# A change to a kernel

A Trainium2 kernel in raw Bass. Each change is traced through the code before it is run; then its result is given, and at the end why.

## The inputs

The reference program's inputs, by name, type and shape:

~~~text
x: float32 [2, 2048, 512]
ctx_1024: float32 [2, 154, 512]
mask_Bx1xSxS2_ff0: float32 [2, 1, 2048, 154]
L0_xattn_wq: float32 [512, 16, 32]
L0_xattn_wk: float32 [512, 16, 32]
L0_xattn_wv: float32 [512, 16, 32]
L0_xattn_wo: float32 [16, 32, 512]
L0_ffn_weight: float32 [512, 512]
L0_ffn_bias: float32 [512]
L0_ffn_so_conv_w: float32 [128, 4]
L0_ffn_so_conv_b: float32 [128]
L0_ffn_so_gamma: float32 [128]
L0_ffn_so_beta: float32 [128]
L0_ffn_so_lin_w: float32 [512, 128]
L0_ffn_so_lin_b: float32 [512]
L0_ffn_si_conv_w: float32 [128, 4]
L0_ffn_si_conv_b: float32 [128]
L0_ffn_si_gamma: float32 [128]
L0_ffn_si_beta: float32 [128]
L0_ffn_si_lin_w: float32 [512, 128]
L0_ffn_si_lin_b: float32 [512]
L1_xattn_W_Q: float32 [512, 512]
L1_xattn_b_Q: float32 [512]
L1_xattn_W_K: float32 [512, 512]
L1_xattn_b_K: float32 [512]
L1_xattn_W_V: float32 [512, 512]
L1_xattn_b_V: float32 [512]
L1_xattn_W_O: float32 [512, 512]
L1_xattn_b_O: float32 [512]
L1_ffn_gate_w: float32 [8, 512]
L1_ffn_w_gate: float32 [8, 256, 512]
L1_ffn_w_up: float32 [8, 256, 512]
L1_ffn_w_down: float32 [8, 512, 256]
~~~

## The kernel

This version passes the check below. Parts that the changes do not touch are left out, as marked.

~~~python
from contextlib import ExitStack
import concourse.bass as bass
from concourse import mybir
F32 = mybir.dt.float32
F32R = mybir.dt.float32r
I32 = mybir.dt.int32
U32 = mybir.dt.uint32
ACT = mybir.ActivationFunctionType
ALU = mybir.AluOpType
AX = mybir.AxisListType
P = 128
D = 512
C = D // P
B = 2
S = 2048
N = B * S
TILES = N // P
GT = 4
GW = GT * P
GROUPS = TILES // GT
GPB = GROUPS // B
H = 16
DH = D // H
QUADS = H // 4
KEYS = 154
KA = 128
KB = 32
KB0 = KEYS - KB
DUP = KA - KB0
QK = 4 * (KA + KB)
EPS = 1e-5
K_TOP = 32
E = 8
I = 256
SLOT_TILES = TILES + E - 1
GONE = -3.0e38
ATT = dict(a_bn=4, a_mv=4, a_ve=1, a_rs=1, a_xn=4, a_tp=4, a_te=4, a_qh=4, qm_done=24, qm_free=24, a_red=20, a_mx=1,
# ... lines 38 to 44 stand in the diff
            si_cw, si_cb, si_g, si_be, si_lw, si_lb, wq1, bq1, wk1, bk1, wv1, bv1, wo1, bo1, gate_w, w_in, w_down, out):
    xs_dram = nc.dram_tensor("sorted_tokens", (SLOT_TILES * P, D), F32, kind="Internal").ap()
    ys_dram = nc.dram_tensor("sorted_outputs", (SLOT_TILES * P, D), F32, kind="Internal").ap()
    x_tiles = x.rearrange("b (t p) d -> p (b t) d", p=P)
    out_tiles = out.rearrange("b (t p) d -> p (b t) d", p=P)
    top = ExitStack()
    with top:
        sems = {}
        def sem(name):
            if name not in sems:
                sems[name] = top.enter_context(nc.semaphore(name))
            return sems[name]
        def at(table, name, group, k):
            return group * table[name] + k
        def scope():
            stack = ExitStack()
            def sb(name, shape, dt=F32):
                return stack.enter_context(nc.sbuf_tensor(name, shape, dt))
            return stack, sb
        bank = [top.enter_context(nc.psum_tensor(f"bank{i}", [P, D], F32)) for i in range(8)]
        def sb(name, shape, dt=F32):
            return top.enter_context(nc.sbuf_tensor(name, shape, dt))
        xr = sb("x_res", [P, TILES, D])
        ident = sb("ident", [P, P])
        zero = sb("zero", [P, C])
        zero_row = sb("zero_row", [P, D])
        bn = sb("bn", [P, GT, 6])
        mv = sb("mv", [P, GT, 2])
        ve = sb("ve", [P, GT])
        expo = sb("expo", [P, TILES])
        rs = sb("rs", [P, GT])
        bn_o = sb("bn_o", [P, GT, 6])
        mv_o = sb("mv_o", [P, GT, 2])
        mv_all = sb("mv_all", [P, TILES, 2])
        rs_all = sb("rs_all", [P, TILES])
        ve_all = sb("ve_all", [P, TILES])
        eps_c = sb("eps_c", [P, TILES])
        att, sb = scope()
        wq = sb("wq", [P, C, D])
# ... lines 84 to 99 left out
        xn = work.enter_context(nc.sbuf_tensor("xn", [P, GT, D], F32))
        xnT = work.enter_context(nc.sbuf_tensor("xnT", [P, C, GW], F32))
        qh = work.enter_context(nc.sbuf_tensor("qh", [P, C, GW], F32R))
        ql = work.enter_context(nc.sbuf_tensor("ql", [P, C, GW], F32R))
        lent = ExitStack()
        rc = lent.enter_context(nc.sbuf_tensor("rc", [P, GW], F32))
        rch = lent.enter_context(nc.sbuf_tensor("rch", [P, GW], F32R))
        rcl = lent.enter_context(nc.sbuf_tensor("rcl", [P, GW], F32R))
        lent.close()
        pr = work.enter_context(nc.sbuf_tensor("probs", [P, 10, GW], F32))
        attnT = xn
        mtmp = work.enter_context(nc.sbuf_tensor("mtmp", [P, 2, D], F32))
        mk_t = work.enter_context(nc.sbuf_tensor("mk_t", [P, GT, KEYS], F32))
        mk_a = work.enter_context(nc.sbuf_tensor("mk_a", [P, GW], F32))
        mk_b = work.enter_context(nc.sbuf_tensor("mk_b", [P, GW], F32))
        work.close()
        ctx_sb = work.enter_context(nc.sbuf_tensor("ctxT", [P, B, C, KEYS], F32))
        ctx_b = work.enter_context(nc.sbuf_tensor("ctx_b", [P, B, C, P], F32))
        wk = work.enter_context(nc.sbuf_tensor("wk", [P, C, D], F32))
        wv = work.enter_context(nc.sbuf_tensor("wv", [P, C, D], F32))
        bk = work.enter_context(nc.sbuf_tensor("bk", [P, C], F32))
        bks = work.enter_context(nc.sbuf_tensor("bks", [P, C], F32))
        bv = work.enter_context(nc.sbuf_tensor("bv", [P, D], F32))
        kf = work.enter_context(nc.sbuf_tensor("kf", [P, 2, KEYS], F32))
        work.close()
        att.close()
        ffn, sb = scope()
        xc = [sb("xc_so", [P, N]), sb("xc_si", [P, N])]
        gst = sb("gst", [P, 2, GROUPS, 6])
        gmv = sb("gmv", [P, 2, 2])
        gve = sb("gve", [P, 2])
        grs = sb("grs", [P, 2])
        gsc = sb("gsc", [P, 2])
        gbi = sb("gbi", [P, 2])
        gtm = sb("gtm", [P, 2])
        cw = sb("cw", [P, 2, 4])
        cb = sb("cb", [P, 2])
        gam = sb("gam", [P, 2])
        bet = sb("bet", [P, 2])
# ... lines 139 to 149 stand in the diff
        fnm = sb("fnm", [P, 2])
        fsum = sb("fsum", [P, 2])
        frc = sb("frc", [P, 2])
        selv = sb("selv", [P, 2, D])
        fxs = sb("fxs", [P, D])
        fxsT = sb("fxsT", [P, D])
        ftmp = sb("ftmp", [P, 2, D])
        fsm = sb("fsm", [P, 2, D])
        sxT = [fxT, sb("sxT", [P, C, GW])]
        ffn.close()
        moe, sb = scope()
        w_in_sb = sb("w_in", [P, E * C * 2 * I])
        w_dn_sb = sb("w_down", [P, E * 2 * D])
        gw = sb("gate_w", [P, C, E])
        mxn = sb("mxn", [P, GT, D])
        mxT = sb("mxT", [P, GT, D])
        below = sb("below", [P, TILES, E])
        cand = sb("cand", [P, TILES, E])
        cmp = sb("cmp", [P, SLOT_TILES, E - 1])
        tiles_f = sb("tiles_f", [P, E])
        start = sb("start", [P, E + 1])
        lgt = sb("lgt", [P, TILES, E])
        top_v = sb("top_v", [P, TILES])
        selx = sb("selx", [P, TILES])
        iota_e = sb("iota_e", [P, E])
        onehot = sb("onehot", [P, TILES, E])
        tri = sb("tri", [P, P])
        ones = sb("ones", [P, P])
        rank = sb("rank", [P, TILES, E])
        cnt = sb("cnt", [P, 2, TILES, E])
        own = sb("own", [P, TILES, E])
        tot = sb("tot", [P, E])
        toti = sb("toti", [P, E], I32)
        prod = sb("prod", [P, TILES, E])
        posf = sb("posf", [P, TILES])
        posi = sb("posi", [P, TILES], I32)
        slot_i = sb("slot_i", [P, SLOT_TILES])
        slot_e = sb("slot_e", [P, SLOT_TILES])
        slot_ei = sb("slot_ei", [P, SLOT_TILES], I32)
# ... lines 189 to 201 left out
        def pipelined(eng, layer, ahead, body):
            ahead(0, 0)
            with eng.Fori(0, GPB - 1) as i:
                body(i, 0, i + 1, 0)
            body(GPB - 1, 0, GPB, 1)
            with eng.Fori(0, GPB - 1) as i:
# ... lines 208 to 246 left out
        def hold(eng, name, value):
            eng.wait_ge(sem(name), value)
            eng.sem_inc(sem("held"), 1)
        def pool_att(pool, layer):
            def rstd(g, b):
                G = layer * GROUPS + g
                pool.wait_ge(sem("a_mv"), at(ATT, "a_mv", G, GT))
                pool.tensor_tensor(ve[:], mv[:, :, 1], eps_c[:, 0:GT], ALU.add).then_inc(sem("a_ve"), 1)
                pool.wait_ge(sem("a_ve"), at(ATT, "a_ve", G, 1))
                pool.tensor_tensor(rs[:], ve[:], expo[:, 0:GT], ALU.pow).then_inc(sem("a_rs"), 1)
                if layer == 1:
                    hold(pool, "a_xn", at(ATT, "a_xn", G, GT))
                    xg = xr[:, bass.ds(g * GT, GT), :]
                    pool.tensor_tensor(xg, xg, bo[:].unsqueeze(1).broadcast_to([P, GT, D]), ALU.add)\
                        .then_inc(sem("a_xb"), 1)
            def body(g, b, n, bn_):
                if n is not None:
# ... lines 264 to 267 left out
        def leave(eng, phase, last, value):
            eng.wait_ge(sem(last), value)
# ... lines 270 to 295 left out
        def act_kv(act, layer):
            scale = float(DH) ** -0.5
            if layer == 1:
                act.wait_ge(sem("bias_in"), 64)
                act.activation(bks[:], bk[:], ACT.Copy, scale=scale).then_inc(sem("bks"), 1)
                act.wait_ge(sem("bks"), 1)
            act.wait_ge(sem("zeroed"), layer * 7 + 7)
            for u in range(B * QUADS):
                bias = bks[:, u % QUADS:u % QUADS + 1] if layer == 1 else 0.0
# ... lines 305 to 307 left out
                act.activation(kf[:, u % 2, :], bank[u % 2][:, 0:KEYS], ACT.Identity, scale=scale, bias=bias)\
                    .then_inc(sem("kT_free"), 1)
                act.wait_ge(sem("kT_free"), U + 3)
                for rows, part, cols in diagonal(u):
                    hi = act.activation(kh[rows, u // QUADS, u % QUADS, cols], kf[rows, u % 2, part], ACT.Copy)
                hi.then_inc(sem("k_hi"), 1)
            act.sem_inc(sem("kv_over"), 1)
        def dve_kv(dve, layer):
# ... lines 316 to 326 left out
            for u in range(B * QUADS):
                U = layer * B * QUADS + u
                dve.wait_ge(sem("k_hi"), U + 1)
                for rows, part, cols in diagonal(u):
                    lo = dve.tensor_tensor(kl[rows, u // QUADS, u % QUADS, cols], kf[rows, u % 2, part],
                                           kh[rows, u // QUADS, u % QUADS, cols], ALU.subtract)
                lo.then_inc(sem("k_split"), 1)
            for b in range(B):
# ... lines 335 to 337 left out
                else:
                    dve.tensor_tensor(va[:, b, :], bank[4][:], bv[:], ALU.add).then_inc(sem("v_free"), 1)
                dve.wait_ge(sem("v_done"), layer * 4 + 2 * b + 2)
                for j in range(4):
                    rows = slice(KB * j, KB * j + KB)
                    dst = vb[rows, b, :, KB * j:KB * j + KB]
                    src = bank[5][rows, :].rearrange("p (q n) -> p q n", q=QUADS)[:, :, KB * j:KB * j + KB]
                    if layer == 0:
                        cp = dve.tensor_copy(dst, src)
                    else:
                        cp = dve.tensor_tensor(dst, src, bv[rows, :].rearrange("p (q n) -> p q n", q=QUADS)
                                               [:, :, KB * j:KB * j + KB], ALU.add)
# ... lines 350 to 367 left out
        def pe_att(pe, layer):
# ... lines 369 to 457 left out
            def project(g, n):
                G = layer * GROUPS + g
                for t in range(GT):
                    if t == 1 and n is not None:
# ... lines 462 to 475 left out
            def body(g, b, n, bn_):
# ... lines 477 to 479 left out
                if n is not None:
                    turn(n)
                for q in range(2):
                    if n is not None:
                        queries(n, q)
                    scores(g, b, q + 2)
                    if n is not None:
                        shifts(n, bn_, q)
                    values(g, b, q + 1)
                if n is not None:
                    queries(n, 2)
                values(g, b, 3)
                if n is not None:
# ... lines 493 to 498 left out
        def act_att(act, layer):
            def feature_major(g):
                G = layer * GROUPS + g
                for t in range(GT):
                    act.wait_ge(sem("a_tp"), at(ATT, "a_tp", G, t + 1))
                    act.activation(xnT[:, :, P * t:P * t + P], bank[t % 2][:].rearrange("p (c n) -> p c n", c=C),
                                   ACT.Copy).then_inc(sem("a_te"), 1)
            def high_queries(g, q):
                G = layer * GROUPS + g
                act.wait_ge(sem("qm_done"), at(ATT, "qm_done", G, 6 * q + 1))
                bias = bq[:, q:q + 1] if layer == 1 else zero[:, q:q + 1]
                act.activation(qh[:, q, :], qm(6 * q)[:], ACT.Identity, bias=bias).then_inc(sem("a_qh"), 1)
            def high_shift(g):
                G = layer * GROUPS + g
                act.wait_ge(sem("a_mt"), at(ATT, "a_mt", G, 1))
                act.activation(neg_max[0:H, :], bank[7][0:H, :], ACT.Copy, scale=-1.0).then_inc(sem("a_mh"), 1)
            def exps(g, q):
                G = layer * GROUPS + g
                for j in range(5):
                    u = 5 * q + j
                    slot = u % 10
                    if layer == 0:
                        act.wait_ge(sem("a_sm"), at(ATT, "a_sm", G, u + 3))
                        act.activation(pr[:, slot, :], pr[:, slot, :], ACT.Exp).then_inc(sem("p_done"), 1)
                    else:
                        act.wait_ge(sem("sc_done"), at(ATT, "sc_done", G, u + 1))
                        act.wait_ge(sem("pv_done"), at(ATT, "pv_done", G, q + 1))
                        act.activation(pr[:, slot, :], bank[4 + u % 2][:], ACT.Exp).then_inc(sem("p_done"), 1)
            def take_values(g, q):
                G = layer * GROUPS + g
                act.wait_ge(sem("pv_done"), at(ATT, "pv_done", G, q + 3))
                act.activation(attnT[:, q, :], bank[6][:], ACT.Copy).then_inc(sem("a_raw"), 1)
# ... lines 531 to 535 left out
            def body(g, b, n, bn_):
# ... lines 537 to 539 left out
                if n is not None:
                    feature_major(n)
                take_values(g, 0)
                for q in range(2):
                    if n is not None:
# ... lines 545 to 547 left out
                if n is not None:
# ... lines 549 to 551 left out
                act.activation(rch[:], rc[:], ACT.Copy).then_inc(sem("a_rh"), 1)
                if n is not None:
# ... lines 554 to 556 left out
        def dve_att(dve, layer):
            def stats(g):
# ... lines 559 to 563 left out
                for t in range(GT):
                    hold(dve, "a_bn", at(ATT, "a_bn", G, t + 1))
                    dve.bn_aggr(mv[:, t, :], bn[:, t, :]).then_inc(sem("a_mv"), 1)
            def normalise(g):
                G = layer * GROUPS + g
                hold(dve, "a_rs", at(ATT, "a_rs", G, 1))
                for t in range(GT):
                    dve.tensor_scalar(xn[:, t, :], tile_of(xr, g, t), mv[:, t, 0:1], rs[:, t:t + 1],
                                      ALU.subtract, ALU.mult).then_inc(sem("a_xn"), 1)
            def low_queries(g, q):
                G = layer * GROUPS + g
                dve.wait_ge(sem("a_qh"), at(ATT, "a_qh", G, q + 1))
                bias = bq[:, q:q + 1] if layer == 1 else zero[:, q:q + 1]
                dve.scalar_tensor_tensor(ql[:, q, :], qm(6 * q)[:], bias, qh[:, q, :], ALU.add, ALU.subtract)\
                    .then_inc(sem("qm_free"), 1)
            def maxima(g, q):
# ... lines 580 to 582 left out
                for t in range(GT + 1):
                    u = 6 * q + 1 + t
                    dve.wait_ge(sem("qm_done"), at(ATT, "qm_done", G, u + 1))
                    if t < GT:
                        dims, args = "p (h k) -> p h k", dict(h=4)
                        dst = mx[:, t, 4 * q:4 * q + 4]
                        mk = mk_t[:, t, 0:KA].unsqueeze(1).broadcast_to([P, 4, KA])
                    else:
                        dims, args = "p (t h k) -> p t h k", dict(t=GT, h=4)
                        dst = mxb[:, :, 4 * q:4 * q + 4]
                        mk = mk_t[:, :, KB0:KEYS].unsqueeze(2).broadcast_to([P, GT, 4, KB])
                    src = qm(u)[:].rearrange(dims, **args)
                    if layer == 0:
# ... lines 596 to 598 left out
                        dve.tensor_tensor(tmp, src, mk, ALU.add).then_inc(sem("qm_free"), 1)
                        dve.wait_ge(sem("qm_free"), at(ATT, "qm_free", G, u + 5))
                        dve.tensor_reduce(dst, tmp, AX.X, ALU.max).then_inc(sem("a_red"), 1)
                    else:
                        dve.tensor_reduce(dst, src, AX.X, ALU.max).then_inc(sem("qm_free"), 1)
# ... lines 604 to 611 left out
            def low_shift(g):
                G = layer * GROUPS + g
                dve.wait_ge(sem("a_mh"), at(ATT, "a_mh", G, 1))
                dve.scalar_tensor_tensor(neg_max[32:32 + H, :], bank[7][0:H, :], -1.0, neg_max[0:H, :],
                                         ALU.mult, ALU.subtract).then_inc(sem("a_ml"), 1)
            def add_mask(g, q):
# ... lines 618 to 623 left out
                for j in range(5):
                    u = 5 * q + j
                    dve.wait_ge(sem("sc_done"), at(ATT, "sc_done", G, u + 1))
                    dve.tensor_tensor(pr[:, u % 10, :], bank[4 + u % 2][:], (mk_a if j < 4 else mk_b)[:], ALU.add)\
# ... lines 628 to 639 left out
            def body(g, b, n, bn_):
# ... lines 641 to 643 left out
                if n is not None:
                    stats(n)
                    normalise(n)
                for q in range(2):
                    if n is not None:
                        low_queries(n, q)
                    add_mask(g, q + 2)
                    if n is not None:
                        maxima(n, q)
                if n is not None:
# ... lines 654 to 656 left out
                if n is not None:
                    maxima(n, 2)
                dve.wait_ge(sem("a_rh"), at(ATT, "a_rh", G, 1))
                dve.tensor_tensor(rcl[:], rc[:], rch[:], ALU.subtract).then_inc(sem("a_rl"), 1)
                if n is not None:
# ... lines 662 to 670 left out
                for t in range(GT):
                    dve.wait_ge(sem("o_done"), at(ATT, "o_done", G, t + 1))
                    dve.tensor_tensor(tile_of(xr, g, t), bank[t % 2][:], tile_of(xr, g, t), ALU.add)\
                        .then_inc(sem("o_free"), 1)
                    if t == 0 and n is not None:
                        low_shift(n)
                    if t >= 1:
                        hold(dve, "o_free", at(ATT, "o_free", G, t + 6))
                        dve.bn_stats(bn_o[:, t - 1, :], tile_of(xr, g, t - 1)).then_inc(sem("o_bn"), 1)
                hold(dve, "o_free", at(ATT, "o_free", G, GT + 6))
                dve.bn_stats(bn_o[:, GT - 1, :], tile_of(xr, g, GT - 1)).then_inc(sem("o_bn"), 1)
                for t in range(GT):
                    hold(dve, "o_bn", at(ATT, "o_bn", G, t + 1))
                    dve.bn_aggr(mv_o[:, t, :], bn_o[:, t, :]).then_inc(sem("o_mv"), 1)
                hold(dve, "o_mv", at(ATT, "o_mv", G, GT))
                dve.tensor_copy(mv_all[:, bass.ds(g * GT, GT), :], mv_o[:]).then_inc(sem("kept"), 1)
            pipelined(dve, layer, ahead, body)
        def pool_all_rstd(pool, layer):
            pool.wait_ge(sem("kept"), (layer + 1) * GROUPS)
            pool.tensor_tensor(ve_all[:], mv_all[:, :, 1], eps_c[:], ALU.add).then_inc(sem("all_ve"), 1)
            pool.wait_ge(sem("all_ve"), layer + 1)
            pool.tensor_tensor(rs_all[:], ve_all[:], expo[:], ALU.pow).then_inc(sem("all_rs"), 1)
        def doubled(eng, ahead, body):
            ahead(0, 0)
            with eng.Fori(0, GROUPS // 2 - 1) as i:
# ... lines 696 to 702 left out
        def dve_stats(dve):
            def normalise(g, par):
                for t in range(GT):
                    hold(dve, "t_tp", at(STAT, "t_tp", g, t + 1))
                    dve.tensor_scalar(fxn[:, t, :], tile_of(xr, g, t), mv_all[:, bass.ds(g * GT + t, 1), 0],
                                      rs_all[:, bass.ds(g * GT + t, 1)], ALU.subtract, ALU.mult)\
                        .then_inc(sem("t_xn"), 1)
            def convolve(g, par):
                hold(dve, "t_te", at(STAT, "t_te", g, 2 * GT))
                hold(dve, "t_cp", at(STAT, "t_cp", g, 2))
                hold(dve, "t_gs", at(STAT, "t_gs", g, 2))
                for c in range(C):
                    for n in range(2):
                        src = sxT[par][:, c, :]
                        if c == 0:
                            dve.tensor_scalar(ge[:, n, :], src, cw[:, n, c:c + 1], cb[:, n:n + 1], ALU.mult, ALU.add)\
                                .then_inc(sem("t_xc"), 1)
                        else:
                            hold(dve, "t_xc", at(STAT, "t_xc", g, 2 * c + n - 1))
                            dve.scalar_tensor_tensor(ge[:, n, :], src, cw[:, n, c:c + 1], ge[:, n, :], ALU.mult,
                                                     ALU.add).then_inc(sem("t_xc"), 1)
                for n in range(2):
                    hold(dve, "t_xc", at(STAT, "t_xc", g, 7 + n))
                    dve.bn_stats(gst[:, n, bass.ds(g, 1), :].rearrange("p a s -> p (a s)"), ge[:, n, :])\
# ... lines 727 to 729 left out
        def pe_stats_group(pe, g):
            for t in range(GT):
                pe.wait_ge(sem("t_xn"), at(STAT, "t_xn", g, t + 1))
                pe.wait_ge(sem("t_te"), at(STAT, "t_te", g, t + 1))
                for c in range(C):
                    mm = pe.transpose(bank[t][:, P * c:P * c + P], fxn[:, t, c::C], ident[:])
                mm.then_inc(sem("t_tp"), 1)
        def act_stats(act):
            def feature_major(g, par):
                for t in range(GT):
                    act.wait_ge(sem("t_tp"), at(STAT, "t_tp", g, t + 5))
                    act.activation(sxT[par][:, :, P * t:P * t + P], bank[t][:].rearrange("p (c n) -> p c n", c=C),
                                   ACT.Copy).then_inc(sem("t_te"), 1)
            def keep(g, par):
                for n in range(2):
                    act.wait_ge(sem("t_xc"), at(STAT, "t_xc", g, 7 + n))
                    act.activation(xc[n][:, bass.ds(g * GW, GW)], ge[:, n, :], ACT.Copy).then_inc(sem("t_cp"), 1)
            doubled(act, feature_major, keep)
        def dve_batch_norm(dve):
            dve.wait_ge(sem("t_gs"), 2 + 2 * GROUPS)
            for n in range(2):
                dve.bn_aggr(gmv[:, n, :], gst[:, n, :, :].rearrange("p g s -> p (g s)")).then_inc(sem("b_mv"), 1)
            dve.wait_ge(sem("b_rs"), 1)
            dve.tensor_tensor(gsc[:], grs[:], gam[:], ALU.mult).then_inc(sem("b_sc"), 1)
            dve.wait_ge(sem("b_sc"), 1)
            dve.tensor_tensor(gtm[:], gmv[:, :, 0], gsc[:], ALU.mult).then_inc(sem("b_sc"), 1)
            dve.wait_ge(sem("b_sc"), 2)
            dve.tensor_tensor(gbi[:], bet[:], gtm[:], ALU.subtract).then_inc(sem("b_sc"), 1)
        def pool_batch_norm(pool):
            pool.wait_ge(sem("b_mv"), 2)
            pool.tensor_tensor(gve[:], gmv[:, :, 1], eps_c[:, 0:2], ALU.add).then_inc(sem("b_ve"), 1)
            pool.wait_ge(sem("b_ve"), 1)
            pool.tensor_tensor(grs[:], gve[:], expo[:, 0:2], ALU.pow).then_inc(sem("b_rs"), 1)
        def pool_ffn_group(pool, g):
            hold(pool, "f_xn", at(FFN, "f_xn", g, GT))
            xg = xr[:, bass.ds(g * GT, GT), :]
            pool.tensor_tensor(xg, xg, bf[:].unsqueeze(1).broadcast_to([P, GT, D]), ALU.add).then_inc(sem("f_xb"), 1)
            pool.wait_ge(sem("f_xb"), at(FFN, "f_xb", g, 1))
            for t in range(GT):
# ... lines 769 to 783 stand in the diff
                    mm = pe.matmul(bank[4 + t % 2][:], fxT[:, c, P * t:P * t + P], wf[:, c, :], start=(c == 0),
                                   stop=(c == C - 1))
                mm.then_inc(sem("full_done"), 1)
            def sparse(t):
                pe.wait_ge(sem("f_xs"), at(FFN, "f_xs", g, t + 1 + GT))
                pe.wait_ge(sem("f_te"), at(FFN, "f_te", g, GT + t + 1))
                for c in range(C):
                    mm = pe.transpose(bank[t % 2][:, P * c:P * c + P], fxs[:, c::C], ident[:])
                mm.then_inc(sem("f_tp"), 1)
                pe.wait_ge(sem("f_te"), at(FFN, "f_te", g, GT + t + 3))
                pe.wait_ge(sem("f_sum"), at(FFN, "f_sum", g, t + 1))
                for c in range(C):
# ... lines 796 to 802 stand in the diff
                for c in range(C):
                    mm = pe.transpose(bank[t % 2][:, P * c:P * c + P], fxn[:, t, c::C], ident[:])
                mm.then_inc(sem("f_tp"), 1)
            pe.wait_ge(sem("f_te"), at(FFN, "f_te", g, GT + 2))
# ... lines 807 to 818 stand in the diff
                    .then_inc(sem("f_te"), 1)
            for t in range(GT):
# ... lines 821 to 830 stand in the diff
                    hold(dve, "f_xs", at(FFN, "f_xs", g, t + 1))
                    dve.tensor_scalar(fxn[:, t, :], tile_of(xr, g, t), mv_all[:, bass.ds(g * GT + t, 1), 0],
                                      rs_all[:, bass.ds(g * GT + t, 1)], ALU.subtract, ALU.mult)\
                        .then_inc(sem("f_xn"), 1)
            def combine(g, t):
                dve.wait_ge(sem("full_free"), at(FFN, "full_free", g, t + 3))
                dve.wait_ge(sem("in_done"), at(FFN, "in_done", g, t + 1))
                dve.wait_ge(sem("f_x"), at(FFN, "f_x", g, t + 1))
                dve.tensor_tensor(fsm[:, t % 2, :], bank[6 + t % 2][:], ftmp[:, t % 2, :], ALU.add)\
                    .then_inc(sem("f_sum"), 1)
            def top(g, t, earlier):
                last = [0, 0]
                def then(n, ins):
# ... lines 844 to 875 stand in the diff
                dve.wait_ge(sem("f_sel"), at(FFN, "f_sel", g, 2 * t + 1))
                dve.wait_ge(sem("f_tp"), at(FFN, "f_tp", g, GT + t))
                dve.scalar_tensor_tensor(fxs[:], selv[:, 1, :], frc[:, 1:2], fxn[:, t, :], ALU.mult, ALU.mult)\
                    .then_inc(sem("f_xs"), 1)
                dve.wait_ge(sem("f_rc"), at(FFN, "f_rc", g, 2 * t + 2))
                dve.wait_ge(sem("f_sel"), at(FFN, "f_sel", g, 2 * t + 2))
                dve.wait_ge(sem("full_done"), at(FFN, "full_done", g, t + 1))
                dve.scalar_tensor_tensor(ftmp[:, t % 2, :], bank[4 + t % 2][:], frc[:, 0:1], selv[:, 0, :],
                                         ALU.mult, ALU.mult).then_inc(sem("full_free"), 1)
            def group(g, before):
                steps[0] = 0
                normalise(g)
                top(g, 0, before)
                for t in range(1, GT):
                    top(g, t, (g, t - 1))
            steps = [0]
            group(0, None)
            with dve.Fori(1, GROUPS) as g:
                group(g, (g - 1, GT - 1))
            combine(GROUPS - 1, GT - 1)
        def sp_experts(sp):
            sp.wait_ge(sem("att1_over"), 5)
            sp.dma_start(gw[:], gate_w.rearrange("(p c) e -> p c e", c=C)).then_inc(sem("gate_in"), 16)
            for e in range(E):
                sp.dma_start(w_in_sb[:, e * C * D:(e + 1) * C * D],
                             w_in[e].rearrange("(p c) n -> p (c n)", c=C)).then_inc(sem("w_in"), 16)
                sp.dma_start(w_dn_sb[:, e * 2 * D:(e + 1) * 2 * D].rearrange("p (i n) -> p i n", i=2),
                             w_down[e].rearrange("(i p) n -> p i n", p=P)).then_inc(sem("w_in"), 16)
            for r in range(4):
                sp.wait_ge(sem(f"scattered{r}"), 16 * TILES // 4)
            def load(k, j):
                sp.dma_start(tx[:, j, :], xs_dram[bass.ds(k * P, P), :]).then_inc(sem(f"tx_in{j}"), 16)
            def store(k, j):
                sp.wait_ge(sem("e_yo"), k + 3)
                sp.dma_start(ys_dram[bass.ds(k * P, P), :], yo[:, j, :]).then_inc(sem(f"ys_out{j}"), 16)
            for k in range(4):
                if k >= 2:
                    sp.wait_ge(sem("tx_used"), k - 1)
                load(k, k % 2)
            store(0, 0)
            with sp.Fori(2, SLOT_TILES // 2) as i:
# ... lines 917 to 928 left out
        def dve_gate_apply(dve, g):
            for t in range(GT):
                hold(dve, "g_tp", at(GATE, "g_tp", g, t + 1))
                dve.tensor_scalar(mxn[:, t, :], tile_of(xr, g, t), mv_all[:, bass.ds(g * GT + t, 1), 0],
                                  rs_all[:, bass.ds(g * GT + t, 1)], ALU.subtract, ALU.mult).then_inc(sem("g_xn"), 1)
        def dve_gate_keep(dve, g):
            hold(dve, "g_lg", at(GATE, "g_lg", g, 2))
            dve.tensor_copy(lgt[:, bass.ds(g * GT, GT), :], bank[4][:, 0:GT * E].rearrange("p (t e) -> p t e", e=E))\
                .then_inc(sem("g_cp"), 1)
        def dve_gate(dve):
            dve.wait_ge(sem("all_rs"), 2)
            dve_gate_apply(dve, 0)
            with dve.Fori(1, GROUPS) as g:
# ... lines 942 to 962 left out
        def act_gate_group(act, g):
            for t in range(GT):
# ... lines 965 to 967 left out
                act.activation(mxT[:, t, :], bank[t][:], ACT.Copy).then_inc(sem("g_te"), 1)
# ... lines 969 to 981 left out
        def dve_sort(dve):
# ... lines 983 to 992 left out
            then(dve.scalar_tensor_tensor(cand[:], below[:], float(E), over(iota_e[:], TILES), ALU.mult, ALU.add))
# ... lines 994 to 999 left out
            src = 0
            shift = 1
            while shift < TILES:
                then(dve.tensor_copy(cnt[:, 1 - src, 0:shift, :], cnt[:, src, 0:shift, :]))
                then(dve.tensor_tensor(cnt[:, 1 - src, shift:, :], cnt[:, src, shift:, :],
                                       cnt[:, src, 0:TILES - shift, :], ALU.add))
                src = 1 - src
                shift *= 2
            then(dve.tensor_scalar(tot[:], cnt[:, src, TILES - 1, :], float(P - 1), None, ALU.add))
# ... lines 1009 to 1012 left out
            for e in range(E):
                then(dve.tensor_tensor(start[:, e + 1:e + 2], start[:, e:e + 1], tiles_f[:, e:e + 1], ALU.add))
            then(dve.tensor_tensor(cmp[:], bc(slot_i[:], E - 1), over(start[:, 1:E], SLOT_TILES), ALU.is_ge))
            then(dve.tensor_reduce(slot_e[:], cmp[:], AX.X, ALU.add))
            dve.tensor_copy(slot_ei[:], slot_e[:]).then_inc(sem("slot_expert"), 1)
            then(dve.tensor_tensor(prod[:], cnt[:, src, :, :], own[:], ALU.subtract))
            then(dve.tensor_tensor(rank[:], bank[0][:, 0:TILES * E].rearrange("p (t e) -> p t e", e=E), prod[:],
                                   ALU.add))
            then(dve.scalar_tensor_tensor(prod[:], over(start[:, 0:E], TILES), float(P), rank[:], ALU.mult, ALU.add))
            then(dve.tensor_tensor(rank[:], prod[:], onehot[:], ALU.mult))
            then(dve.tensor_reduce(posf[:], rank[:], AX.X, ALU.add))
            dve.tensor_copy(posi[:], posf[:]).then_inc(sem("places"), 1)
            dve.wait_ge(sem("s_exp"), 1)
            then(dve.tensor_scalar(rwe[:], rwe[:], 1.0, None, ALU.add))
            then(dve.reciprocal(rw[:], rwe[:]))
            then(dve.tensor_tensor(srs[:], rs_all[:], rw[:], ALU.mult))
            for t in range(TILES):
                if t >= 4:
                    dve.wait_ge(sem(f"scattered{t % 4}"), 16 * (t // 4))
                dve.tensor_scalar(xs[:, t % 4, :], xr[:, t, :], mv_all[:, t, 0:1], srs[:, t:t + 1], ALU.subtract,
# ... lines 1033 to 1045 left out
        def pe_experts(pe):
# ... lines 1047 to 1079 left out
            with pe.Fori(0, (SLOT_TILES - 3) // 2) as i:
# ... lines 1081 to 1088 left out
            last = SLOT_TILES - 1
            into(last - 1, 1)
            turn_h(last - 2, 0)
            turn(last, 0, last // 2)
            down(last - 2, 0)
            into(last, 0)
            turn_h(last - 1, 1)
            down(last - 1, 1)
            turn_h(last, 0)
            down(last, 0)
        def act_experts(act):
# ... lines 1100 to 1102 left out
            with act.Fori(0, SLOT_TILES // 2) as i:
# ... lines 1104 to 1106 left out
        def dve_experts(dve):
# ... lines 1108 to 1128 left out
            with dve.Fori(0, (SLOT_TILES - 3) // 2) as i:
                step(2 * i, 0)
                step(2 * i + 1, 1)
            last = SLOT_TILES - 1
            step(last - 2, 0)
            product_turned(last - 1, 1)
            product(last, 0)
            outputs(last - 1, 1)
            product_turned(last, 0)
            outputs(last, 0)
# ... lines 1139 to 1149 left out
        def dve_final(dve):
            for t in range(TILES):
                dve.wait_ge(sem(f"gathered{t % 3}"), 16 * (t // 3 + 1))
                dve.tensor_tensor(xr[:, t, :], xr[:, t, :], yg[:, t % 3, :], ALU.add).then_inc(sem("final"), 1)
        @block.sync
        def _(sp):
# ... lines 1156 to 1195 left out
            with sp.Fori(1, GPB) as i:
                load_x(i + 1)
                load_masks(0, i)
            with sp.Fori(0, GPB - 1) as i:
# ... lines 1200 to 1204 left out
            for n, (a, b_, g_, be_, l_, lb_) in enumerate([(so_cw, so_cb, so_g, so_be, so_lw, so_lb),
# ... lines 1206 to 1208 left out
                sp.dma_start(gam[:, n:n + 1], g_.rearrange("(p a) -> p a", a=1)).then_inc(sem("ffn_in"), 16)
                sp.dma_start(bet[:, n:n + 1], be_.rearrange("(p a) -> p a", a=1)).then_inc(sem("ffn_in"), 16)
                sp.dma_start(lw[:, n, :], l_).then_inc(sem("ffn_in"), 16)
                sp.dma_start(lb[:, n, :], lb_.partition_broadcast(P)).then_inc(sem("ffn_in"), 16)
            sp.dma_start(wf[:], w_ffn.rearrange("(p c) n -> p c n", c=C)).then_inc(sem("ffn_in"), 16)
            sp.dma_start(bf[:], b_ffn.partition_broadcast(P)).then_inc(sem("ffn_in"), 16)
            sp.sem_inc(sem("ffn_over"), 1)
            load_weights(1)
            sp.sem_inc(sem("att1_over"), 1)
            sp_experts(sp)
        @block.gpsimd
        def _(pool):
            pool_constants(pool)
            pool_att_setup(pool, 0)
            enter_groups(pool, 0)
            pool_att(pool, 0)
            leave(pool, "att0_over", "a_rs", 8)
            pool_all_rstd(pool, 0)
            pool_batch_norm(pool)
            with pool.Fori(0, GROUPS) as g:
                pool_ffn_group(pool, g)
            leave(pool, "ffn_over", "f_x", 2 + 8 * 4)
            pool_att_setup(pool, 1)
            enter_groups(pool, 1)
            pool_att(pool, 1)
            leave(pool, "att1_over", "a_xb", 8)
            pool_all_rstd(pool, 1)
            pool.wait_ge(sem("att1_over"), 5)
            pool_sort(pool)
            pool_scatter(pool)
            pool_gather(pool)
        @block.tensor
        def _(pe):
            pe_kv(pe, 0)
            pe_att_start(pe, 0)
            pe_att(pe, 0)
            leave(pe, "att0_over", "o_done", GROUPS * GT)
            pe.sem_inc(sem("t_tp"), 4)
            pe.wait_ge(sem("att0_over"), 5)
# ... lines 1248 to 1255 stand in the diff
            pe_att_start(pe, 1)
            pe_att(pe, 1)
            leave(pe, "att1_over", "o_done", 2 * GROUPS * GT)
            pe.wait_ge(sem("att1_over"), 5)
            pe.sem_inc(sem("g_tp"), 4)
            pe.sem_inc(sem("g_lg"), 1)
            pe.wait_ge(sem("gate_in"), 16)
            with pe.Fori(0, GROUPS) as g:
                pe_gate_group(pe, g)
            pe_sort(pe)
            pe_experts(pe)
        @block.scalar
        def _(act):
            act.sem_inc(sem("kT_free"), 2)
            act.sem_inc(sem("a_te"), 2)
            act_kv(act, 0)
            enter_groups(act, 0)
            act_att(act, 0)
            leave(act, "att0_over", "a_rh", GROUPS)
            act.sem_inc(sem("t_te"), 4)
            act.sem_inc(sem("t_cp"), 2)
# ... lines 1277 to 1287 stand in the diff
            enter_groups(act, 1)
            act_att(act, 1)
            leave(act, "att1_over", "a_rh", 2 * GROUPS)
            act.sem_inc(sem("g_te"), 4)
            act.wait_ge(sem("att1_over"), 5)
            with act.Fori(0, GROUPS) as g:
                act_gate_group(act, g)
            act.wait_ge(sem("s_top"), 1)
            act.activation(rwe[:], top_v[:], ACT.Exp, scale=-1.0).then_inc(sem("s_exp"), 1)
            act_experts(act)
        @block.vector
        def _(dve):
            dve.sem_inc(sem("k_split"), 2)
            dve.sem_inc(sem("v_free"), 2)
            dve.sem_inc(sem("qm_free"), 4)
            dve.sem_inc(sem("o_free"), 6)
            dve.sem_inc(sem("a_raw"), 1)
            dve.sem_inc(sem("mask_t_free"), 1)
            dve.sem_inc(sem("a_sm"), 2)
            dve.sem_inc(sem("a_red"), 2)
            dve.sem_inc(sem("a_at"), 1)
            dve.sem_inc(sem("mask_free"), 1)
            dve_kv(dve, 0)
            enter_groups(dve, 0)
# ... lines 1312 to 1324 stand in the diff
            leave(dve, "ffn_over", "f_sum", 2 + 8 * 4)
            dve.wait_ge(sem("ffn_over"), 5)
            dve_kv(dve, 1)
            enter_groups(dve, 1)
            dve_att(dve, 1)
            leave(dve, "att1_over", "kept", 2 * GROUPS)
            dve.sem_inc(sem("ys_out0"), 16)
            dve.sem_inc(sem("ys_out1"), 16)
            dve.sem_inc(sem("g_cp"), 1)
            dve.sem_inc(sem("e_te"), 2)
            dve.sem_inc(sem("e_hh"), 2)
            dve.sem_inc(sem("e_hT"), 2)
            dve.sem_inc(sem("e_yo"), 2)
            dve.wait_ge(sem("att1_over"), 5)
            dve_gate(dve)
            dve_sort(dve)
            dve_experts(dve)
            dve_final(dve)
_INS = ["x", "ctxT", "mask", "maskT", "wq0", "wk0", "wv0", "wo0", "w_ffn", "b_ffn", "so_cw", "so_cb", "so_g", "so_be",
        "so_lw", "so_lb", "si_cw", "si_cb", "si_g", "si_be", "si_lw", "si_lb", "wq1", "bq1", "wk1", "bk1", "wv1", "bv1",
        "wo1", "bo1", "gate_w", "w_in", "w_down"]
def kernel(**inputs):
    import numpy as _np
    import concourse.bacc as _bacc
    from concourse import mybir as _mybir
    from concourse.bass_utils import run_bass_kernel_spmd as _run
    a = {k: _np.asarray(v) for k, v in inputs.items()}
    f, t = "L0_ffn_", "L1_xattn_"
    given = dict(
        x=a["x"], ctxT=a["ctx_1024"].transpose(0, 2, 1), mask=a["mask_Bx1xSxS2_ff0"],
        maskT=a["mask_Bx1xSxS2_ff0"][:, 0].transpose(0, 2, 1),
        wq0=a["L0_xattn_wq"].reshape(D, D), wk0=a["L0_xattn_wk"].reshape(D, D), wv0=a["L0_xattn_wv"].reshape(D, D),
        wo0=a["L0_xattn_wo"].reshape(D, D), w_ffn=a[f + "weight"], b_ffn=a[f + "bias"],
        so_cw=a[f + "so_conv_w"], so_cb=a[f + "so_conv_b"], so_g=a[f + "so_gamma"], so_be=a[f + "so_beta"],
        so_lw=a[f + "so_lin_w"].T, so_lb=a[f + "so_lin_b"], si_cw=a[f + "si_conv_w"], si_cb=a[f + "si_conv_b"],
        si_g=a[f + "si_gamma"], si_be=a[f + "si_beta"], si_lw=a[f + "si_lin_w"].T, si_lb=a[f + "si_lin_b"],
        wq1=a[t + "W_Q"].T, bq1=a[t + "b_Q"].reshape(C, P).T, wk1=a[t + "W_K"].T, bk1=a[t + "b_K"].reshape(C, P).T, wv1=a[t + "W_V"].T,
        bv1=a[t + "b_V"], wo1=a[t + "W_O"].T, bo1=a[t + "b_O"], gate_w=a["L1_ffn_gate_w"].T,
        w_in=_np.concatenate([a["L1_ffn_w_gate"], a["L1_ffn_w_up"]], axis=1).transpose(0, 2, 1),
# ... lines 1364 to 1366 left out
    for name in _INS:
        v = _np.ascontiguousarray(given[name])
        arrays[f"in_{name}"] = v
        args.append(nc.dram_tensor(f"in_{name}", v.shape, _mybir.dt.from_np(v.dtype), kind="ExternalInput").ap())
    args.append(nc.dram_tensor("out_x", (B, S, D), F32, kind="ExternalOutput").ap())
# ... lines 1372 to 1374 left out
~~~

## The check

Each version is built for the chip and then run in the instruction-level simulator with its race detector on. The run must end, and the outputs must be finite and agree with the reference within bounds. A version can fail by a data race, a semaphore race, a deadlock, NaN or inf, wrong values, a read of memory that it has not written, or a refusal by the build. The simulator fills memory that was never written with NaN and refuses most reads of bytes that still belong to an earlier tile. The race detector takes semaphore waits and drains, with what follows from them, as order. Queue order serves between TensorE's matmuls and transposes, except in the row-tile case below; on another engine it does not order a compute instruction's write after an earlier compute instruction's read, whatever the distance. It also counts as data races, when nothing orders them, two engines on one PSUM bank and 32-partition quadrant, reads included; two matmuls from different row tiles of one tiling mode into one bank and quadrant; and two Pool instructions in which different Q7 cores both read or both write the same 16 partitions, the cores being counted from each operand's start partition. A wait on an engine's compute instruction covers its earlier compute instructions. Most reads of SBUF or PSUM bytes last written under another tensor's name are refused, padding included.

## Change 1, to the kernel above

~~~diff
--- before.py
+++ after.py
@@ -38,7 +38,7 @@
            a_mt=1, a_mh=1, a_ml=1, sc_done=20, a_sm=20, p_done=20, pv_done=4, a_raw=4, a_rc=1, a_rh=1, a_rl=1,
            spread=4, a_at=4, o_done=4, o_free=4, o_bn=4, o_mv=4)
 STAT = dict(t_xn=4, t_tp=4, t_te=4, t_xc=8, t_cp=2, t_gs=2)
-FFN = dict(f_xn=4, f_xb=1, f_tp=8, f_te=8, f_ge=2, lg_done=8, lg_free=8, f_top=64, f_nm=8, f_ex=8, f_rc=8, f_sel=8,
+FFN = dict(f_xn=4, f_xb=1, f_tp=8, f_te=8, f_ge=2, lg_done=8, f_top=64, f_nm=8, f_ex=8, f_rc=8, f_sel=8,
            f_xs=4, full_done=4, full_free=4, in_done=4, f_sum=4, f_x=4)
 GATE = dict(g_xn=4, g_tp=4, g_te=4, g_lg=1, g_cp=1)
 def program(nc, x, ctxT, mask, maskT, wq0, wk0, wv0, wo0, w_ffn, b_ffn, so_cw, so_cb, so_g, so_be, so_lw, so_lb,
@@ -139,11 +139,12 @@
         wf = sb("wf", [P, C, D])
         lw = sb("lw", [P, 2, D])
         lb = sb("lb", [P, 2, D])
+        lbr = sb("lbr", [P, 2, D], F32R)
+        one_r = sb("one_r", [P, P], F32R)
         bf = sb("bf", [P, D])
         fxn = sb("fxn", [P, GT, D])
         fxT = sb("fxT", [P, C, GW])
         ge = sb("ge", [P, 2, GW])
-        Lg = sb("Lg", [P, 2, D])
         Wk = sb("Wk", [P, 2, 2, D])
         ex = sb("ex", [P, 2, D])
         m8 = sb("m8", [P, 2, 8])
@@ -769,15 +770,16 @@
                 hold(pool, "f_sum", at(FFN, "f_sum", g, t + 3))
                 pool.tensor_tensor(tile_of(xr, g, t), tile_of(xr, g, t), fsm[:, t % 2, :], ALU.add)\
                     .then_inc(sem("f_x"), 1)
-        def pe_ffn_group(pe, g):
-            def logits(t):
-                for n in (1, 0):
-                    u = 2 * t + 1 - n
-                    pe.wait_ge(sem("lg_free"), at(FFN, "lg_free", g, u + 1))
-                    if t == 0:
-                        pe.wait_ge(sem("f_ge"), at(FFN, "f_ge", g, 2 - n))
-                    pe.matmul(bank[2 + u % 2][:], ge[:, n, P * t:P * t + P], lw[:, n, :], start=True, stop=True)\
-                        .then_inc(sem("lg_done"), 1)
+        def pe_logits(pe, g, t):
+            for n in (1, 0):
+                pe.wait_ge(sem("f_top"), at(FFN, "f_top", g, 16 * t + 4 - n))
+                pe.wait_ge(sem("f_ex"), at(FFN, "f_ex", g, 2 * t + 2 - n))
+                if t == 0:
+                    pe.wait_ge(sem("f_ge"), at(FFN, "f_ge", g, 2 - n))
+                pe.matmul(bank[3 - n][:], ge[:, n, P * t:P * t + P], lw[:, n, :], start=True, stop=False)
+                pe.matmul(bank[3 - n][:], one_r[0:64, :], lbr[0:64, n, :], start=False, stop=True)\
+                    .then_inc(sem("lg_done"), 1)
+        def pe_ffn_group(pe, g, following):
             def full(t):
                 pe.wait_ge(sem("full_free"), at(FFN, "full_free", g, t + 1))
                 for c in range(C):
@@ -796,7 +798,6 @@
                     mm = pe.matmul(bank[6 + t % 2][:], fxsT[:, P * c:P * c + P], wf[:, c, :], start=(c == 0),
                                    stop=(c == C - 1))
                 mm.then_inc(sem("in_done"), 1)
-            logits(0)
             for t in range(GT):
                 pe.wait_ge(sem("f_xn"), at(FFN, "f_xn", g, t + 1))
                 pe.wait_ge(sem("f_te"), at(FFN, "f_te", g, t + 1))
@@ -807,12 +808,15 @@
             for t in range(GT):
                 full(t)
                 if t + 1 < GT:
-                    logits(t + 1)
+                    pe_logits(pe, g, t + 1)
+                elif following is not None:
+                    pe_logits(pe, following, 0)
                 sparse(t)
-        def act_ffn_group(act, g):
+        def act_gelu(act, g):
             for n in (1, 0):
                 act.activation(ge[:, n, :], xc[n][:, bass.ds(g * GW, GW)], ACT.Gelu, bias=gbi[:, n:n + 1],
                                scale=gsc[:, n:n + 1]).then_inc(sem("f_ge"), 1)
+        def act_ffn_group(act, g, following):
             for t in range(GT):
                 act.wait_ge(sem("f_tp"), at(FFN, "f_tp", g, t + 1))
                 act.activation(fxT[:, :, P * t:P * t + P], bank[t % 2][:].rearrange("p (c n) -> p c n", c=C), ACT.Copy)\
@@ -821,10 +825,21 @@
                 for n in (1, 0):
                     u = 2 * t + 1 - n
                     act.wait_ge(sem("f_nm"), at(FFN, "f_nm", g, u + 1))
-                    act.activation(ex[:, n, :], Lg[:, n, :], ACT.Exp, bias=fnm[:, n:n + 1],
+                    act.activation(ex[:, n, :], bank[3 - n][:], ACT.Exp, bias=fnm[:, n:n + 1],
                                    accum_out=fsum[:, n:n + 1]).then_inc(sem("f_ex"), 1)
+                if t == GT - 1 and following is not None:
+                    act_gelu(act, following)
                 act.wait_ge(sem("f_tp"), at(FFN, "f_tp", g, GT + t + 1))
                 act.activation(fxsT[:], bank[t % 2][:], ACT.Copy).then_inc(sem("f_te"), 1)
+        def act_bias_rows(act):
+            act.wait_ge(sem("bias_zero"), 2)
+            act.activation(lbr[0:1, :, :], lb[0:1, :, :], ACT.Copy).then_inc(sem("bias_hi"), 1)
+        def dve_bias_rows(dve):
+            dve.memset(lbr[:].bitcast(F32), 0.0).then_inc(sem("bias_zero"), 1)
+            dve.memset(one_r[:].bitcast(F32), 1.0).then_inc(sem("bias_zero"), 1)
+            dve.wait_ge(sem("bias_hi"), 1)
+            dve.tensor_tensor(lbr[32:33, :, :], lb[0:1, :, :], lbr[0:1, :, :], ALU.subtract)\
+                .then_inc(sem("bias_lo"), 1)
         def dve_ffn(dve):
             def normalise(g):
                 for t in range(GT):
@@ -844,32 +859,28 @@
                     steps[0] += 1
                     last[n] = steps[0]
                     ins.then_inc(sem("f_top"), 1)
-                for n in (1, 0):
-                    u = 2 * t + 1 - n
-                    dve.wait_ge(sem("lg_done"), at(FFN, "lg_done", g, u + 1))
-                    dve.tensor_tensor(Lg[:, n, :], bank[2 + u % 2][:], lb[:, n, :], ALU.add).then_inc(sem("lg_free"), 1)
                 for k in range(K_TOP // 8):
                     for n in (1, 0):
                         if k == 0:
-                            hold(dve, "lg_free", at(FFN, "lg_free", g, 2 * t + 4 - n))
+                            hold(dve, "lg_done", at(FFN, "lg_done", g, 2 * t + 2 - n))
                         else:
-                            hold(dve, "f_top", at(FFN, "f_top", g, last[n]))
-                        src = Lg[:, n, :] if k == 0 else Wk[:, n, 1 - k % 2, :]
+                            hold(dve, "f_top", at(FFN, "f_top", g, 16 + last[n]))
+                        src = bank[3 - n][:] if k == 0 else Wk[:, n, 1 - k % 2, :]
                         then(n, dve.max(m8[:, n, :], src))
                     for n in (1, 0):
-                        hold(dve, "f_top", at(FFN, "f_top", g, last[n]))
+                        hold(dve, "f_top", at(FFN, "f_top", g, 16 + last[n]))
                         if k == 0:
                             dve.tensor_scalar(fnm[:, n:n + 1], m8[:, n, 0:1], -1.0, None, ALU.mult)\
                                 .then_inc(sem("f_nm"), 1)
-                        src = Lg[:, n, :] if k == 0 else Wk[:, n, 1 - k % 2, :]
+                        src = bank[3 - n][:] if k == 0 else Wk[:, n, 1 - k % 2, :]
                         then(n, dve.match_replace(Wk[:, n, k % 2, :], m8[:, n, :], src, GONE))
                     if k == 2 and earlier:
                         combine(*earlier)
                 for n in (1, 0):
                     u = 2 * t + 1 - n
-                    dve.wait_ge(sem("f_ex"), at(FFN, "f_ex", g, u + 1))
+                    dve.wait_ge(sem("f_ex"), at(FFN, "f_ex", g, u + 3))
                     dve.reciprocal(frc[:, n:n + 1], fsum[:, n:n + 1]).then_inc(sem("f_rc"), 1)
-                    dve.wait_ge(sem("f_top"), at(FFN, "f_top", g, last[n]))
+                    dve.wait_ge(sem("f_top"), at(FFN, "f_top", g, 16 + last[n]))
                     dve.scalar_tensor_tensor(selv[:, n, :], Wk[:, n, 1, :], 0.9 * GONE, ex[:, n, :], ALU.is_le,
                                              ALU.mult).then_inc(sem("f_sel"), 1)
                 dve.wait_ge(sem("f_rc"), at(FFN, "f_rc", g, 2 * t + 1))
@@ -1248,8 +1259,11 @@
             pe.wait_ge(sem("ffn_in"), 14 * 16)
             with pe.Fori(0, GROUPS) as g:
                 pe_stats_group(pe, g)
-            with pe.Fori(0, GROUPS) as g:
-                pe_ffn_group(pe, g)
+            pe.wait_ge(sem("bias_lo"), 1)
+            pe_logits(pe, 0, 0)
+            with pe.Fori(0, GROUPS - 1) as g:
+                pe_ffn_group(pe, g, g + 1)
+            pe_ffn_group(pe, GROUPS - 1, None)
             leave(pe, "ffn_over", "in_done", 8 * 4)
             pe.wait_ge(sem("ffn_over"), 5)
             pe_kv(pe, 1)
@@ -1277,11 +1291,14 @@
             act.sem_inc(sem("f_te"), 2)
             act.wait_ge(sem("att0_over"), 5)
             act.wait_ge(sem("ffn_in"), 14 * 16)
+            act_bias_rows(act)
             act_stats(act)
             act.wait_ge(sem("b_sc"), 3)
             act.wait_ge(sem("t_cp"), 2 + 2 * GROUPS)
-            with act.Fori(0, GROUPS) as g:
-                act_ffn_group(act, g)
+            act_gelu(act, 0)
+            with act.Fori(0, GROUPS - 1) as g:
+                act_ffn_group(act, g, g + 1)
+            act_ffn_group(act, GROUPS - 1, None)
             leave(act, "ffn_over", "f_te", 2 + 8 * 8)
             act.wait_ge(sem("ffn_over"), 5)
             act_kv(act, 1)
@@ -1312,13 +1329,15 @@
             dve_att(dve, 0)
             leave(dve, "att0_over", "kept", GROUPS)
             dve.sem_inc(sem("t_gs"), 2)
-            dve.sem_inc(sem("lg_free"), 2)
+            dve.sem_inc(sem("f_top"), 16)
+            dve.sem_inc(sem("f_ex"), 2)
             dve.sem_inc(sem("full_free"), 2)
             dve.sem_inc(sem("f_x"), 2)
             dve.sem_inc(sem("f_xs"), 4)
             dve.sem_inc(sem("f_sum"), 2)
             dve.wait_ge(sem("att0_over"), 5)
             dve.wait_ge(sem("ffn_in"), 14 * 16)
+            dve_bias_rows(dve)
             dve_stats(dve)
             dve_batch_norm(dve)
             dve_ffn(dve)
~~~

### Trace

1. Diff in order.
   - FFN table: `lg_free` goes.
   - Buffers: `Lg` [P,2,D] F32 goes; `lbr` [P,2,D] F32R and `one_r` [P,P] F32R arrive.
   - PE: `logits` becomes `pe_logits`, with waits on `f_top` and `f_ex`, banks `3 - n`, and a second matmul with K=64; it is called one tile ahead, across groups.
   - ACT: `act_gelu` is split out and called for `following`; Exp reads `bank[3 - n]`; `act_bias_rows` is new (`bias_zero`, `bias_hi`).
   - DVE: `dve_bias_rows` is new (`bias_lo`); the bias add into `Lg` goes; `max` and `match_replace` at k=0 read `bank[3 - n]`; `f_top` waits shift by 16 and the `f_ex` wait by 2.
   - Engine blocks: loops run to `GROUPS - 1` with a peeled last group; DVE seeds `f_top` by 16 and `f_ex` by 2.

2. Space. `Lg` is 2*512*4 = 4096 bytes per partition, `lbr` the same, `one_r` 512 bytes. Growth is 512 bytes, so no sum is needed.

3. Who writes the new names before their first read? `dve.memset(lbr[:].bitcast(F32), 0.0)` covers all of `lbr`, and the second memset covers `one_r`. ACT waits `bias_zero` 2, then writes row 0. DVE waits `bias_hi` 1, then reads row 0 and writes row 32 from `lb` and `lbr` at partition 0. Both inputs start in one quadrant. PE waits `bias_lo` 1 before `pe_logits(pe, 0, 0)`. Rows 0 to 63 are therefore written: row 0 high part, row 32 low part, zeros elsewhere. The product with ones adds hi + lo to every output row, which is the bias.

4. Are the operands of the second matmul legal? `one_r[0:64, :]` is [64,128] and `lbr[0:64, n, :]` is [64,512], both F32R from partition 0, with one bank as output. The first matmul has K=128 and `start=True`; the second has `start=False`. Row tiles matter only within one tiling mode by the check's rule, and these two use 128 and 64 rows. Whether the builder objects to the F32 bitcast of a memset is not shown by any printed line; the Trainium skill does not say.

5. Counts on `f_top`, 64 per group, seeded 16. In each tile the order at k=0 is max n=1 (1), max n=0 (2), match_replace n=1 (3), match_replace n=0 (4).
   - PE wait: `16 * t + 4 - n`. For g=0, t=0 it is 3 and 4, met by the seed.
   - For t=1, n=1 it is 19 = 16 + 3, the replace of bank 2 at t=0; n=0 gives 20.
   - For `following` = 1, t=0 it is 67 = 16 + 48 + 3, the replace of t=3 in group 0.

   So the matmul overwrites a bank only after DVE's last read of it. On `f_ex`, seeded 2, PE waits `2 * t + 2 - n`: t=1, n=1 gives 3, the first Exp of t=0. DVE's `u + 3` at t=0, n=1 gives 3 as well. These agree.

6. Can the look-ahead deadlock? For group 0, after `full(3)` PE runs `pe_logits(1, 0)`, which needs `f_ge` 3. ACT gives it after both Exps of t=3, which need `f_nm`, which needs `lg_done` of t=3, issued by PE earlier. DVE's `combine` of t=2 needs `in_done` from `sparse(2)`, also earlier. No cycle appears. The last group passes None, and gelu runs 8 times in all.

7. Is `ge` overwritten too early? `act_gelu(following)` comes after the Exps of t=3, whose `f_nm` follows `lg_done` of both t=3 matmuls for each n. Both reads by PE are over. The first gelu follows `b_sc` 3, and thereby DVE's wait on `t_gs`. This holds.

8. Banks 2 and 3 now have two readers. What separates ACT from DVE on one bank? Previously DVE copied the bank to `Lg` in SBUF and ACT read `Lg`. Now take g=0, t=0, n=1, bank 2. DVE issues, in order:
   - `hold(dve, "lg_done", ...)` at 1, then `dve.max(m8[:, 1, :], bank[2][:])`, `f_top` 17;
   - max on bank 3, `f_top` 18;
   - `hold` on `f_top` 17, then `dve.tensor_scalar(fnm[:, n:n + 1], ...)` with `.then_inc(sem("f_nm"), 1)`, so `f_nm` 1;
   - `then(n, dve.match_replace(Wk[:, n, k % 2, :], m8[:, n, :], src, GONE))` with `src = bank[3 - n][:]`, again bank 2.

   ACT's only wait is `act.wait_ge(sem("f_nm"), at(FFN, "f_nm", g, u + 1))` at 1, and then Exp reads `bank[3 - n][:]`, bank 2, over 512 columns and 128 partitions.

9. Does any line order that `match_replace` against that Exp? ACT's wait covers instructions up to the `tensor_scalar`; the replace comes after it in DVE's queue. The replace is preceded only by the hold on `f_top`, DVE's own semaphore. DVE waits for `f_ex` only after the whole k loop. So neither side waits for the other: the Exp on bank 2 and the replace on bank 2 are unordered, on all four quadrants.

   The Trainium skill's PSUM page says that ScalarE and VectorE reads of one bank and quadrant collide, reads against reads included. The check counts it as a data race too.

10. The same for n=0: `f_nm` 2 releases Exp on bank 3 while the replace of bank 3 follows. It repeats for every tile. Could the later `f_top` wait of PE help? It orders PE's overwrite, not the two readers.

11. Would something fail earlier? The stats phase uses banks 0 to 3 as before, with `bias_lo` work only in SBUF. The first `pe_logits` writes to banks 2 and 3 follow `f_ge`, hence all the stats reads by ACT. The seeds are added by DVE before its phase barrier increments, and ACT's `f_ex` increments come after that barrier. A build complaint about the F32R operands is possible but unsupported by a printed line.

12. Weighing. The counts, the look-ahead and the bias rows hold. The fault is the missing order between ACT's Exp and DVE's first `match_replace` on the same PSUM bank, present on every schedule from the first FFN tile. The forecast is a data race, a PSUM bank conflict; a build refusal ranks second.

Verdict before the run: it fails with a data race (chance of passing: 4 in 100).

### Result

The version failed with a data race.

~~~text
PsumBankConflict: PSUM bank conflict (core 0): Activation READ(bank2) and the earlier DVE READ(bank2) both use PSUM bank 2, partitions 0-31, and nothing orders them: the earlier instruction is DVE instruction #994 and engine Activation is only synchronized with DVE instructions through #993.
Prior Instruction I-8356 : DVE MatchReplace out=[dt.float32@Wk_set+1024:[[2048, 128], [1, 512]]] in=[dt.float32@m8_set+8:[[16, 128], [1, 8]], dt.float32@bank2_set:[[512, 128], [1, 512]]] imm_value=-3e+38  update:S[f_top]++1
Current Instruction I-5595 : ACT Activation wait:S[f_nm]>=R[Activation_tmp_5578] out=[dt.float32@ex_set+512:[[1024, 128], [1, 512]], dt.float32@fsum_set+1:[[2, 128], [1, 1]]] in=[dt.float32@bank2_set:[[512, 128], [1, 512]], dt.float32@fnm_set+1:[[2, 128], [1, 1]], 1, 0] func=ActivationFunctionType.Exp  update:S[f_ex]++1
~~~

## Trying a fix

Step 9 found this: DVE instruction #994 is its `match_replace` on bank 2, instruction #993 the `tensor_scalar` behind `f_nm`, and I-5595 the Exp. Exp must wait for that replace, counted by `f_top` as 19 for n=1 and 20 for n=0 at g=0, t=0.

~~~diff
--- before.py
+++ after.py
@@ -826,4 +826,5 @@
                     u = 2 * t + 1 - n
                     act.wait_ge(sem("f_nm"), at(FFN, "f_nm", g, u + 1))
+                    act.wait_ge(sem("f_top"), at(FFN, "f_top", g, 16 * t + 20 - n))
                     act.activation(ex[:, n, :], bank[3 - n][:], ACT.Exp, bias=fnm[:, n:n + 1],
                                    accum_out=fsum[:, n:n + 1]).then_inc(sem("f_ex"), 1)
~~~

The count is the seed 16, plus 16 per tile, plus 3 or 4, so each Exp follows the last DVE read of its bank. DVE asks for `f_ex` only after the k loop, so the wait closes no cycle, and later `f_top` increments follow the counted ones. Moving `f_nm` behind the replace instead would expose `m8` to the next `max`. The remaining risk is a later fault, perhaps in the bias rows' values. Chance of passing: 88 in 100.

The patched version passed the check.

The run confirms that the added `f_top` wait orders each Exp after the first `match_replace` on its bank, and no second fault showed; the patched version was not run on a chip. It cures the fault and gives up only the overlap of those two on one bank, which the rule forbids. The `f_nm` wait kept before it is now redundant, since the replace follows the `tensor_scalar` in DVE's queue. The try's "must wait" is stricter than the rule, which asks only that the two be ordered: a replace that waited for the `f_ex` increment of that Exp would also keep them apart, but that was not run.

## Why change 1 failed

The message and the Trainium skill's PSUM page give the rule: ScalarE and VectorE may not use one bank and quadrant together, reads included. Before the change both read `Lg` in SBUF, and DVE alone read the bank. On a chip the results would be at risk wherever the two overlap in time; this kernel was not run there.

The trace in hindsight. Steps 8 and 9 decided it, and step 10 rightly sets aside PE's `f_top` wait.

The doubts in steps 4 and 11 about the F32R operands, the bitcast memset and the K=64 matmul are settled for the build and simulator, because the patched version keeps them and passes. The look-ahead of step 6 is settled likewise. In step 2, "so no sum is needed" does not follow from a growth of 512 bytes, with part of the allocations left out; that the buffers fit is shown by the build.

Step 11 says that DVE adds the seeds before its phase barrier increments. The printed block has them after `leave(dve, "att0_over", "kept", GROUPS)`, whose body is partly left out but which is likely where DVE raises the barrier. The conclusion stands for another reason: ACT's Exp waits for `f_nm`, which DVE raises after the seeds, so ACT's `f_ex` increments follow them.

The fault of step 10 on bank 3 has the same form, and the one added line covers both banks.

To carry over. When a change drops an SBUF copy and lets two engines read a PSUM bank directly, list every access to that bank on each engine, writes included, and check that each pair from two engines on a common 32-partition quadrant is ordered, in either direction. A wait on an instruction that comes before an access in its engine's queue does not cover that access.
